# A change to a kernel

A Trainium2 kernel in raw Bass. Each change is traced through the code before it is run; then its result is given, and at the end why.

## The inputs

The reference program's inputs, by name, type and shape:

~~~text
x: float32 [4096, 128]
adj: float32 [4096, 4096]
L0_gnn_W: float32 [128, 128]
L0_gnn_B: float32 [128]
L1_gnn_gat_W: float32 [3, 128, 128]
L1_gnn_gat_a: float32 [3, 256, 1]
L1_gnn_edge_Wih: float32 [384, 128]
L1_gnn_edge_Whh: float32 [384, 128]
L1_gnn_edge_bih: float32 [384]
L1_gnn_edge_bhh: float32 [384]
L1_gnn_node_Wih: float32 [384, 128]
L1_gnn_node_Whh: float32 [384, 128]
L1_gnn_node_bih: float32 [384]
L1_gnn_node_bhh: float32 [384]
~~~

## The kernel

This version passes the check below. Parts that the changes do not touch are left out, as marked.

~~~python
from contextlib import ExitStack
import concourse.bass as bass
from concourse import mybir
F32 = mybir.dt.float32
BF16 = mybir.dt.bfloat16
FP8 = mybir.dt.float8e4
U32 = mybir.dt.uint32
I32 = mybir.dt.int32
U8 = mybir.dt.uint8
ALU = mybir.AluOpType
ACT = mybir.ActivationFunctionType
AX = mybir.AxisListType.X
P = 128
N = 4096
NT = N // P
SEG = 4
SEGW = N // SEG
CAND = 8 * SEG
# ... lines 19 to 22 left out
RANK, KEY, VAL, OWN = 0, CAND, 2 * CAND, 3 * CAND
BASE, MID = OWN + 1, OWN + 2
PAY = OWN + 8
# ... lines 26 to 39 left out
class Chain:
    def __init__(self, eng, sem):
        self.eng, self.sem, self.n = eng, sem, 0
# ... lines 43 to 45 left out
    def mark(self, ins):
        self.n += 1
        ins.then_inc(self.sem, 1)
    def wait(self):
        self.eng.wait_ge(self.sem, self.n)
    def link(self, ins):
        self.mark(ins)
        self.wait()
# ... lines 54 to 75 left out
def build(nc, d, out):
# ... lines 77 to 82 left out
    with root:
        def sb(name, shape, dt, ctx=root):
            return ctx.enter_context(nc.sbuf_tensor(name, shape, dt))
        def ps(name, shape, dt, ctx=root):
            return ctx.enter_context(nc.psum_tensor(name, shape, dt))
        def sem(name, ctx):
            return root.enter_context(nc.semaphore(name))
# ... lines 90 to 98 left out
        m["segoff"] = sb("segoff", [P, CAND], F32)
# ... lines 100 to 102 left out
        m["before"] = sb("before", [P, P], F32)
# ... lines 104 to 165 left out
def constants(nc, ctx, sb, sem, m, bufs, d):
    oi = sb("own_i", [P, 1], I32, ctx)
    si = sb("segoff_i", [P, CAND], I32, ctx)
# ... lines 169 to 187 left out
    def _(pool):
# ... lines 189 to 207 left out
        pool.affine_select(out=m["before"][:, :], in_=m["before"][:, :], compare_op=ALU.is_gt, fill=0.0,
                           base=0, pattern=[[1, P]], channel_multiplier=-1)
        pool.affine_select(out=m["center"][:, :], in_=m["center"][:, :], compare_op=ALU.is_gt, fill=0.0,
# ... lines 211 to 218 left out
    def _(dve):
# ... lines 220 to 226 left out
        dve.tensor_scalar(past[:, :], m["edge1"][:, :], float(HALF_EDGES + 1), -float(HALF_EDGES), ALU.is_gt, ALU.mult)
# ... lines 228 to 243 left out
    S = sb("S", [P, 2, WINDOWS, HALF], F32, ctx)
    flat_g = G[:, :, :, :].rearrange("p b c y -> p (b c y)")
    flat_s = S[:, :, :, :].rearrange("p b v i -> p (b v i)")
    bufs = {"G": G, "S": S, "W0": flat_s[:, 0:SUM], "B0": flat_s[:, SUM:2 * SUM]}
    bufs["gw"], bufs["gwT"] = (flat_g[:, i * HEADS * P:(i + 1) * HEADS * P].rearrange("p (k c) -> p k c", c=P)
                               for i in range(2))
    bufs["a6"] = flat_g[0:2 * HEADS, 6 * P:7 * P]
    bufs["a6T"] = flat_g[:, 7 * P:7 * P + 2 * HEADS]
    bufs["s_adj"] = [sem(f"s_adj{b}", ctx) for b in range(2)]
    bufs["s_part"] = [sem(f"s_x_part{i}", ctx) for i in range(4)]
    bufs["s_w0"] = sem("s_load0", ctx)
    return bufs
def extract(nc, ctx, sb, ps, sem, m, bufs, d, table_d, padded_d, msg_d):
    FOUR = 4
    NG = NT // FOUR
    TINY = 1e-15
    ROOT = float(P) ** 0.5
    adj_d = d["adj"]
    G, S = bufs["G"], bufs["S"]
    W0, B0, gw, gwT, a6, a6T = (bufs[n] for n in ("W0", "B0", "gw", "gwT", "a6", "a6T"))
    w = gru_weights(m)
    msg = m["A"][:, N:N + NT * SUM].rearrange("p (t c) -> p t c", c=SUM)
    X = half_of(m, 1).rearrange("p (t c) -> p t c", c=P)
    sg = sb("sg", [P, 2, SEGW], BF16, ctx)
    SD = sb("SD", [P, 2, P], F32, ctx)
    mt = sb("mt", [P, 2, SUM], F32, ctx)
    pos = sb("pos", [P, CAND], U32, ctx)
    posf = sb("posf", [P, CAND], F32, ctx)
    there = sb("there", [P, CAND], F32, ctx)
    zero = sb("zero", [P, CAND], F32, ctx)
    pay = sb("pay", [P, 2, PAY], F32, ctx)
    Q = sb("Q", [P, EDGES], F32, ctx)
    eo = sb("eo", [P, CHUNKS, KEPT], F32, ctx)
    kv = sb("kv", [P, CHUNKS, 2, KEPT], F32, ctx)
    idx = sb("idx", [P, 2, CHUNKS], U32, ctx)
    z = sb("z", [P, 2, CHUNKS + 1], F32, ctx)
    q = sb("q", [P, 2, CHUNKS + 1], F32, ctx)
    e = sb("e", [P, 2, CHUNKS + 1], F32, ctx)
    wt = sb("wt", [P, 2, CHUNKS + 1], F32, ctx)
    negm = sb("negm", [P, 2], F32, ctx)
    rstd = sb("rstd1", [P, 2], F32, ctx)
    shift = sb("shift1", [P, 2], F32, ctx)
    junk = sb("junk", [P, P], BF16, ctx)
    hrow = sb("hrow", [P, 2, P], F32, ctx)
    WA = sb("WA", [P, 2 * HEADS], F32, ctx)
    none = sb("none", [1, ROW], F32, ctx)
    badrow = sb("badrow", [P, 1], F32, ctx)
    psT = ps("psT", [P, 2, SEGW], BF16, ctx)
    psE = ps("psE", [P, 2, 512], F32, ctx)
    psB = ps("psB", [P, 512], F32, ctx)
    psY = ps("psY", [P, 2, 512], F32, ctx)
    psH = ps("psH1", [P, 512], F32, ctx)
    psTf = psT[:, :, :].rearrange("p b j -> p (b j)").bitcast(F32).rearrange("p (b j) -> p b j", b=2)
    psV = psH[:, P:P + NT * 2 * HEADS].rearrange("p (t k) -> p t k", k=2 * HEADS)
    pa, pwa, pbias = psB[:, 16:22], psB[:, 24:30], psE[:, 0, 0:8]
    s_adj, s_part, s_w0 = bufs["s_adj"], bufs["s_part"], bufs["s_w0"]
    s_xt, s_xc, s_mp, s_ms, s_mst = (sem(n, ctx) for n in ("s_xt", "s_xc", "s_mp", "s_ms", "s_mst"))
    s_we, s_at, s_ac, s_wo, s_wac = (sem(n, ctx) for n in ("s_we", "s_at", "s_ac", "s_wo", "s_wac"))
    s_x = [sem(f"s_x{b}", ctx) for b in range(2)]
    s_tab = [sem(f"s_tab{b}", ctx) for b in range(2)]
# ... lines 304 to 313 stand in the diff
    s_gv, s_gp, s_ga, s_gt, s_gs = m["gates"]
    weight_names = [("L1_gnn_edge_Wih", "ih", 0), ("L1_gnn_node_Wih", "ih", 1),
                    ("L1_gnn_edge_Whh", "hh", 0), ("L1_gnn_node_Whh", "hh", 1)]
    raw, bi, bh, bsum = w["raw"], w["bi"], w["bh"], w["bsum"]
    bias_loads = []
    for j, gru in enumerate(("edge", "node")):
        of_x = d[f"L1_gnn_{gru}_bih"].rearrange("(g p) -> g p", p=P)
        of_h = d[f"L1_gnn_{gru}_bhh"].rearrange("(g p) -> g p", p=P)
        bias_loads += [(bi[4 * j:4 * j + 3, :], of_x), (bh[4 * j:4 * j + 2, :], of_h[0:2, :]),
                       (bh[4 * j + 3:4 * j + 4, :], of_h[2:3, :])]
    block = ctx.enter_context(nc.Block())
    def has(t, lag):
        return not early(t, lag) and not over(t, NT + lag)
    @block.sync
    def _(sp):
        for g in range(NG):
            sp.wait_ge(s_ms, g + 1)
            sp.dma_start(msg_d[g * FOUR * P:(g + 1) * FOUR * P, :].rearrange("(t p) c -> p t c", p=P),
                         msg[:, g * FOUR:(g + 1) * FOUR, :]).then_inc(s_mst, 16)
        sp.wait_ge(s_mst, 16 * NG)
        for t in range(1, NT + 5):
            if t < NT:
                if t >= 2:
                    sp.wait_ge(s_scan, t - 1)
                    sp.wait_ge(s_sign, SEG * (t - 1))
                load_rows(sp, m, bufs, adj_d, t)
            if 2 <= t < NT + 2:
                if t >= 4:
                    sp.wait_ge(s_sum, t - 3)
                sp.dma_start(mt[:, t % 2, :], msg_d[(t - 2) * P:(t - 1) * P, :]).then_inc(s_x[t % 2], 16)
            if t >= 5:
                u = t - 5
                sp.wait_ge(s_h, u + 1)
                sp.dma_start(table_d[u * P:(u + 1) * P, 0:P], hrow[:, u % 2, :]).then_inc(s_tab[u % 2], 16)
            if t == NT:
                sp.wait_ge(s_scan, NT - 1)
                sp.wait_ge(s_sign, SEG * (NT - 1))
                sp.dma_start(w["gatW"], d["L1_gnn_gat_W"].rearrange("k c e -> c k e")).then_inc(s_wl, 16)
                for i, (n, _, _) in enumerate(weight_names):
                    sp.dma_start(raw[:, i, :, :], d[n].rearrange("(g p) c -> p g c", p=P)).then_inc(s_wl, 16)
            if t == NT + 2:
                sp.wait_ge(s_zero, 1)
                for dst, src in bias_loads:
                    sp.dma_start(dst, src).then_inc(s_bl, 16)
        sp.wait_ge(s_none, 1)
        sp.dma_start(padded_d[N:N + 1, :], none[:, :]).then_inc(s_tab[0], 16)
        sp.wait_ge(s_tab[0], 16 * (NT // 2 + 1))
        sp.wait_ge(s_tab[1], 16 * NT // 2)
    @block.gpsimd
    def _(pool):
        def clear(t, b, h):
            pool.wait_ge(s_adj[b], 32 * (h + 1))
            blk = m["A"][:, bass.ds(b * N + t * P, P)]
            pool.tensor_tensor(blk, blk, m["offdiag"][:, :], ALU.mult).then_inc(s_off, 1)
        def keep_scan(t, b):
            pool.wait_ge(s_pay, t + 1)
            pool.tensor_tensor(m["bm"][:, t, :], pay[:, b, BASE:BASE + 2], m["back"][:, :], ALU.add)
            pool.tensor_copy(m["last"][:, bass.ds(t, 1), :], pay[:, b, VAL + 7:VAL + CAND:8].unsqueeze(1))\
                .then_inc(s_kept, 1)
        def windows(t, b):
# ... lines 374 to 383 left out
        def power(t, b):
            pool.wait_ge(s_var, t + 1)
            if not early(t, 2):
                pool.wait_ge(s_h, t - 1)
# ... lines 388 to 390 left out
            pool.tensor_scalar(shift[:, at], negm[:, at], rstd[:, at], ROOT, ALU.mult, ALU.mult).then_inc(s_shift, 1)
# ... lines 392 to 395 left out
            for c in range(CHUNKS):
                pool.indirect_dma_start(G[:, b, c, :], None, msg_d[:, :],
                                        bass.IndirectOffsetOnAxis(ap=idx[:, b, c:c + 1], axis=0))\
                    .then_inc(s_gath[b], 16)
                if c == 0 and t < NT - 2:
                    clear(t + 2, b, t // 2 + 1)
        def step(t, b, h):
            if t == 0:
                clear(1, 1, 0)
            if has(t, 1):
                keep_scan(t - 1, 1 - b)
            if has(t, 2):
                windows(t - 2, b)
            if has(t, 3):
                power(t - 3, 1 - b)
            if has(t, 1):
                if early(t, 2):
                    pool.wait_ge(s_mst, 16 * NG)
                gather(t - 1, 1 - b)
        clear(0, 0, 0)
        for t in range(NT + 3):
            step(t, t % 2, t // 2)
    @block.vector
    def _(dve):
        ch = Chain(dve, s_ch)
        def step(t, b, h):
            a = 1 - b
            scanned, packed, weighed = not over(t, NT), has(t, 1), has(t, 2)
            ch.restart()
            top, key, rank = (pay[:, b, at:at + CAND] for at in (VAL, KEY, RANK))
            ed = psE[:, a, 0:CHUNKS * SENT].rearrange("p (c y) -> p c y", y=SENT)
            if packed:
                record = m["rec_all"][:, t - 1, :]
                groups = m["rec_all"][:, t - 1, 0:REC * CHUNKS].rearrange("p (g c) -> p g c", c=CHUNKS)
            shape = [P, CHUNKS, KEPT]
            seg = lambda g: m["A"][:, b * N + g * SEGW:b * N + (g + 1) * SEGW]
            best = lambda g: pay[:, b, VAL + 8 * g:VAL + 8 * g + 8]
            find = lambda g: dve.max_index(pos[:, 8 * g:8 * g + 8], best(g), seg(g))
            if scanned:
                dve.wait_ge(s_off, t + 1)
                if not early(t, 2):
                    dve.wait_ge(s_kept, t - 1)
                dve.sem_inc(s_gv, 1)
                dve.max(best(0), seg(0))
            if weighed:
                dve.wait_ge(s_exp, t - 1)
                if not early(t, 4):
                    dve.wait_ge(s_prod, t - 3)
                    dve.wait_ge(s_dg, t - 3)
                dve.sem_inc(s_gv, 1)
                dve.scalar_tensor_tensor(wt[:, b, :], z[:, b, :], 1.0, e[:, b, :], ALU.is_lt, ALU.mult)\
                    .then_inc(s_wt, 1)
            if scanned:
                dve.max(best(1), seg(1))
                dve.max(best(2), seg(2))
            if packed:
                dve.wait_ge(s_edge, t)
                dve.sem_inc(s_gv, 1)
                ch.mark(dve.tensor_tensor(eo[:, :, :], ed[:, :, ERANK:ERANK + KEPT], spread(m["edge1"][:, :], 2, shape),
# ... lines 455 to 477 stand in the diff
                    dve.wait_ge(s_sum, t - 2)
                    dve.sem_inc(s_gv, 1)
# ... lines 480 to 497 stand in the diff
                dve.tensor_scalar(Q[:, :], Q[:, :], posf[:, CAND - 1:CAND], None, ALU.is_lt)
                dve.tensor_tensor(key, pos[:, :], m["segoff"][:, :], ALU.add).then_inc(s_pay, 1)
        ch.link(dve.memset(pay[:, :, :], 0.0))
        dve.memset(zero[:, :], 0.0)
        dve.memset(none[:, :], 0.0).then_inc(s_none, 1)
        for b in range(2):
            ch.mark(dve.tensor_copy(pay[:, b, OWN:OWN + 1], m["own"][:, :]))
        ch.wait()
        dve.wait_ge(s_w0, 64)
        dve.tensor_reduce(W0[:, P:SUM], W0[:, 0:P], AX, ALU.add)
        dve.tensor_reduce(B0[:, P:SUM], B0[:, 0:P], AX, ALU.add).then_inc(s_we, 1)
        dve.wait_ge(s_at, 1)
        dve.tensor_copy(a6T, pa)
        dve.tensor_copy(gwT, psH[:, 0:HEADS * P].rearrange("p (k c) -> p k c", c=P)).then_inc(s_ac, 1)
        dve.wait_ge(s_wo, 1)
        dve.tensor_copy(WA[:, :].rearrange("p (g k) -> p k g", g=2), pwa.rearrange("p (k g) -> p k g", g=2))\
            .then_inc(s_wac, 1)
        dve.wait_ge(s_we, 1)
        for g in range(NG):
            dve.wait_ge(s_mp, g + 1)
            dve.wait_ge(s_xt, min(g + 2, NG))
            bank = psTf if g % 2 else psY[:, :, :]
            dve.tensor_tensor(msg[:, g * FOUR:(g + 1) * FOUR, :].rearrange("p (i j) c -> p i j c", j=2),
                              bank[:, :, 0:2 * SUM].rearrange("p i (j c) -> p i j c", c=SUM),
                              spread(spread(B0, 1, [P, 2, SUM]), 1, [P, 2, 2, SUM]), ALU.add).then_inc(s_ms, 1)
        all_steps(dve, step, 2)
        ch.restart()
        dve.wait_ge(s_mask, NT * SEG)
        dve.memset(bi, 0.0)
        dve.memset(bh, 0.0).then_inc(s_zero, 1)
        flat = Q[:, 0:NT * 6].rearrange("p (a t) -> p a t", t=NT)
        bad, sgs, cnt = flat[:, 0:4, :], flat[:, 4, :], flat[:, 5, :]
        dve.wait_ge(s_edge, NT)
        dve.wait_ge(s_kept, NT)
        ch.mark(dve.tensor_reduce(sgs, m["signs"][:, :, :], AX, ALU.add))
        ch.mark(dve.tensor_scalar(cnt, m["bm"][:, :, 1], -1.0, 3.0, ALU.mult, ALU.add))
        ch.mark(dve.tensor_tensor(bad[:, 2, :], m["bm"][:, :, 0], m["bm"][:, :, 1], ALU.add))
        ch.link(dve.tensor_reduce(bad[:, 3, :], m["last"][:, :, :], AX, ALU.max))
        ch.link(dve.scalar_tensor_tensor(cnt, m["bm"][:, :, 0], -2.0, cnt, ALU.mult, ALU.add))
        dve.tensor_tensor(bad[:, 0, :], sgs, cnt, ALU.not_equal)
        dve.tensor_scalar(bad[:, 1, :], cnt, float(SLOTS), None, ALU.is_gt)
        dve.tensor_scalar(bad[:, 2, :], bad[:, 2, :], 2.0 - HALF_EDGES, None, ALU.is_lt)
        ch.link(dve.tensor_scalar(bad[:, 3, :], bad[:, 3, :], 0.0, None, ALU.is_gt))
        dve.tensor_reduce(badrow[:, :], Q[:, 0:4 * NT], AX, ALU.add).then_inc(s_bad, 1)
        for i, s in ((0, s_wt1), (2, s_wt2)):
            dve.wait_ge(s, 1)
            key = weight_names[i][1]
            dve.tensor_copy(w[key], psTf[:, :, 0:3 * P]).then_inc(s_wc, 1)
        dve.wait_ge(s_bl, 16 * len(bias_loads))
        dve.tensor_tensor(bsum, bi, bh, ALU.add).then_inc(s_bias, 1)
        dve.wait_ge(s_bt, 1)
        columns = pbias.rearrange("p (j g) -> p j g", g=4)
        ch.link(dve.tensor_scalar(m["bias8"][:, :, :], columns, 0.5, None, ALU.mult))
        dve.tensor_copy(m["bias8"][:, :, 2:3], columns[:, :, 2:3])
        dve.wait_ge(s_cntd, 1)
        dve.tensor_scalar(m["flag"][:, :], psB[0:1, 48:49], 1.0, None, ALU.min)
        dve.wait_ge(s_v, NT)
        dve.tensor_copy(m["V"][:, :, :], psV)
    @block.scalar
    def _(act):
# ... lines 558 to 561 left out
        def sign(t, b, g):
# ... lines 563 to 566 left out
            act.sem_inc(s_ga, 1)
            act.activation(sg[:, g % 2, :], m["A"][:, b * N + g * SEGW:b * N + (g + 1) * SEGW], ACT.Sign,
                           accum_out=m["signs"][:, t, g:g + 1]).then_inc(s_sign, 1)
        def keep(t, g):
            act.wait_ge(s_turn, SEG * t + g + 1)
            act.sem_inc(s_ga, 1)
            act.activation(m["maskT"][:, 8 * g:8 * g + 8, bass.ds(t * P, P)],
                           psT[:, g % 2, :].rearrange("p (j i) -> p j i", i=P), ACT.Copy,
                           scale=float(FP8_ONE)).then_inc(s_mask, 1)
        def expo(t, b):
            act.wait_ge(s_q, t + 1)
            act.sem_inc(s_ga, 1)
            act.activation(e[:, b, :], q[:, b, :], ACT.Square, bias=m["minus"][:, :]).then_inc(s_sq, 1)
            act.wait_ge(s_sq, t + 1)
            act.sem_inc(s_ga, 1)
            act.activation(e[:, b, :], e[:, b, :], ACT.Exp, scale=-2.0).then_inc(s_exp, 1)
        def diagonal(t, b):
            act.wait_ge(s_wt, t + 1)
            if not early(t, 2):
                act.wait_ge(s_sum, t - 1)
            act.sem_inc(s_ga, 1)
            act.activation(SD[:, b, :], m["ident"][:, :], ACT.Copy, scale=wt[:, b, CHUNKS:CHUNKS + 1])\
                .then_inc(s_dg, 1)
        def spread_of(t, b):
            act.wait_ge(s_sum, t + 1)
            if not early(t, 2):
                act.wait_ge(s_shift, t - 1)
            act.sem_inc(s_ga, 1)
            act.activation(negm[:, b:b + 1], psY[:, b, P:SUM], ACT.Copy, scale=-1.0 / (P * ROOT)).then_inc(s_neg, 1)
            act.wait_ge(s_neg, t + 1)
            act.sem_inc(s_ga, 1)
            act.activation(junk[:, :], psY[:, b, 0:P], ACT.Square, bias=negm[:, b:b + 1], scale=1.0 / ROOT,
                           accum_out=rstd[:, b:b + 1]).then_inc(s_var, 1)
        def normalise(t, b, stored):
            act.wait_ge(s_shift, t + 1)
            if not early(t, 2):
                act.wait_ge(s_tab[b], 16 * stored)
                act.wait_ge(s_ht, t - 1)
            act.sem_inc(s_ga, 1)
            act.activation(hrow[:, b, :], psY[:, b, 0:P], ACT.Identity, bias=shift[:, b:b + 1],
                           scale=rstd[:, b:b + 1]).then_inc(s_h, 1)
        def keep_h(t):
            act.wait_ge(s_ht, t + 1)
            act.sem_inc(s_ga, 1)
            act.activation(m["yT"][:, t, :], psH[:, 0:P], ACT.Copy).then_inc(s_htc, 1)
        def step(t, b, h):
            scanned = not over(t, NT)
            if scanned:
                sign(t, b, 0)
                if not early(t, 1):
                    keep(t - 1, 3)
            elif not over(t, NT + 1):
                keep(t - 1, 3)
            if has(t, 4):
                normalise(t - 4, b, h - 2)
            if has(t, 2):
                diagonal(t - 2, b)
            if scanned:
                sign(t, b, 1)
                keep(t, 0)
            if has(t, 3):
                spread_of(t - 3, 1 - b)
            if scanned:
                sign(t, b, 2)
                keep(t, 1)
            if has(t, 5):
# ... lines 633 to 638 stand in the diff
                act.activation(Q[:, :], m["iota"][:, :], ACT.Abs, bias=pay[:, b, MID:MID + 1],
                               scale=2.0).then_inc(s_dist, 1)
            if has(t, 1):
                expo(t - 1, 1 - b)
        all_steps(act, step, 5)
    @block.tensor
    def _(pe):
        pe.wait_ge(s_w0, 64)
        for k in range(HEADS):
            pe.transpose(psH[:, k * P:(k + 1) * P], gw[:, k, :], m["ident"][:, :])
        pe.transpose(pa, a6, m["ident"][0:2 * HEADS, 0:2 * HEADS]).then_inc(s_at, 1)
        pe.wait_ge(s_ac, 1)
        for k in range(HEADS):
            last = pe.matmul(pwa[:, 2 * k:2 * k + 2], gwT[:, k, :], a6T[:, 2 * k:2 * k + 2], start=True, stop=True)
        last.then_inc(s_wo, 1)
        def message(g):
            pe.wait_ge(s_xc, g + 1)
            if g >= 2:
                pe.wait_ge(s_ms, g - 1)
            bank = psTf if g % 2 else psY[:, :, :]
            for j in range(FOUR):
                at = (j % 2) * SUM
                last = pe.matmul(bank[:, j // 2, at:at + SUM], m["yT"][:, g * FOUR + j, :], W0, start=True, stop=True)
            last.then_inc(s_mp, 1)
        pe.wait_ge(s_we, 1)
        for g in range(NG):
            if g % 2 == 0:
                pe.wait_ge(s_part[g // 2], 16)
            if g >= 2:
                pe.wait_ge(s_xc, g - 1)
            for j in range(FOUR):
                last = pe.transpose(psE[:, g % 2, j * P:(j + 1) * P], X[:, g * FOUR + j, :], m["ident"][:, :])
            last.then_inc(s_xt, 1)
            if g:
                message(g - 1)
        message(NG - 1)
        pe.wait_ge(s_ms, NG)
        pe.wait_ge(s_wac, 1)
        def turn(t, g):
            pe.wait_ge(s_sign, SEG * t + g + 1)
            if not (t == 0 and g < 2):
                pe.wait_ge(s_mask, SEG * t + g - 1)
            for j in range(8):
                last = pe.transpose(psT[:, g % 2, j * P:(j + 1) * P], sg[:, g % 2, j * P:(j + 1) * P],
                                    m["identb"][:, :])
            last.then_inc(s_turn, 1)
        def place_edges(t):
            pe.wait_ge(s_cnt, t + 1)
            pe.matmul(psB[:, 0:1], m["before"][:, :], posf[:, CAND - 1:CAND], start=True, stop=True)
            pe.matmul(psB[:, 1:2], m["center"][:, :], posf[:, CAND - 1:CAND], start=True, stop=True)\
                .then_inc(s_base, 1)
        def hand_over(t, b):
            pe.wait_ge(s_pay, t + 1)
            for c in range(CHUNKS):
                last = pe.matmul(psE[:, b, c * SENT:(c + 1) * SENT].rearrange("p (g y) -> p g y", y=7),
                                 Q[:, c * P:(c + 1) * P],
                                 pay[:, b, :].rearrange("p (g y) -> p g y", y=8)[:, :, 0:7], start=True, stop=True)
            last.then_inc(s_edge, 1)
        def total(t, b, h):
            pe.wait_ge(s_prod, t + 1)
            pe.wait_ge(s_dg, t + 1)
            pe.wait_ge(s_gath[b], 16 * CHUNKS * (h + 1))
            pe.wait_ge(s_x[b], 16 * (h + 1))
            if not early(t, 2):
                pe.wait_ge(s_h, t - 1)
            out = psY[:, b, 0:SUM]
            pe.matmul(out, m["yT"][:, t, :], m["eye"][:, :], start=True, stop=False)
            pe.matmul(out, SD[:, b, :], mt[:, b, :], start=False, stop=False)
            for v in range(WINDOWS):
                side = v // (WINDOWS // 2)
                last = pe.matmul(psY[side * HALF:(side + 1) * HALF, b, 0:SUM], S[:, b, v, :], G[:, b, v - side, :],
                                 start=False, stop=(v % 3 == 2))
            last.then_inc(s_sum, 1)
        def turn_h(t, b):
            pe.wait_ge(s_h, t + 1)
            pe.transpose(psH[:, 0:P], hrow[:, b, :], m["ident"][:, :]).then_inc(s_ht, 1)
        def values(t):
            pe.wait_ge(s_htc, t + 1)
            pe.matmul(psV[:, t, :], m["yT"][:, t, :], WA[:, :], start=True, stop=True).then_inc(s_v, 1)
        def step(t, b, h):
            if has(t, 1):
                hand_over(t - 1, 1 - b)
            if has(t, 6):
                values(t - 6)
            if has(t, 5):
                turn_h(t - 5, 1 - b)
            if t < NT:
# ... lines 726 to 735 stand in the diff
        pe.wait_ge(s_mask, NT * SEG)
        pe.wait_ge(s_wl, 16 * 5)
        for n, s in ((0, s_wt1), (2, s_wt2)):
            if n:
                pe.wait_ge(s_wc, 1)
            for i in range(2):
                for g in range(3):
                    last = pe.transpose(psTf[:, i, g * P:(g + 1) * P], raw[:, n + i, g, :], m["ident"][:, :])
            last.then_inc(s, 1)
        pe.wait_ge(s_bias, 1)
        pe.transpose(pbias, bsum[0:8, :], m["ident"][0:8, 0:8]).then_inc(s_bt, 1)
        pe.wait_ge(s_bad, 1)
        pe.matmul(psB[0:1, 48:49], badrow[:, :], m["ones"][:, 0:1], start=True, stop=True).then_inc(s_cntd, 1)
    return w
def first_norm_dense(nc, root, ctx, sb, ps, sem, m, d, table_d, padded_d):
    FOUR = 4
    NG = NT // FOUR
    w = {}
    w["W0"] = sb("W0_fd", [P, P], F32, root)
    w["gatW"] = sb("gatW_fd", [P, HEADS, P], F32, root)
    w["ih"] = sb("ihT_fd", [P, 2, 3 * P], F32, root)
    w["hh"] = sb("hhT_fd", [P, 2, 3 * P], F32, root)
    w["bias3"] = sb("bias3_fd", [3, 2, 4 * P], BF16, root)
    w["ones3"] = sb("ones3_fd", [3, P], BF16, root)
    w["bias8"] = sb("bias8_fd", [P, 2, 4], F32, root)
    w["V"] = sb("V_fd", [P, NT, 2 * HEADS], F32, root)
    w["H"] = half_of(m, 1).rearrange("p (t c) -> p t c", c=P)
    w["mv"] = sb("mv_all_fd", [P, NT, 2], F32, root)
    w["rstd"] = sb("rstd_fd", [P, NT], F32, root)
    s_var, s_sd = sem("s_var_fd", ctx), sem("s_sd_fd", ctx)
    bias_d = nc.dram_tensor("bias_rows", (3, 8 * P), BF16).ap()
    B0 = sb("B0_fd", [P, P], F32, ctx)
    WA = sb("WA_fd", [P, 2 * HEADS], F32, ctx)
    a6 = sb("a6_fd", [2 * HEADS, P], F32, ctx)
    a6T = sb("a6T_fd", [P, 2 * HEADS], F32, ctx)
    gwT = sb("gwT_fd", [P, HEADS, P], F32, ctx)
    raw = half_of(m, 0)[:, 0:12 * P].rearrange("p (i g c) -> p i g c", g=3, c=P)
    bi = sb("bi_fd", [8, P], F32, ctx)
    bh = sb("bh_fd", [8, P], F32, ctx)
    bsum = sb("bsum_fd", [8, P], F32, ctx)
    parts = sb("bias_parts_fd", [8, 3, P], BF16, ctx)
    H = w["H"]
    hT = m["yT"]
    yb = sb("yb_fd", [P, 2, FOUR, P], F32, ctx)
    none = sb("none_fd", [1, ROW], F32, ctx)
    st = sb("st_fd", [P, FOUR, 6], F32, ctx)
    mv = sb("mv_fd", [P, FOUR, 2], F32, ctx)
    psM = ps("psM_fd", [P, 2, FOUR, P], F32, ctx)
    pw = ps("pw_fd", [P, 4, 512], F32, ctx)
    pg = ps("pg_fd", [P, 512], F32, ctx)
    small = ps("small_fd", [P, 512], F32, ctx)
    pa, pwa = small[:, 0:2 * HEADS], small[:, 16:16 + 2 * HEADS]
    psV = small[:, 64:64 + NT * 2 * HEADS].rearrange("p (t k) -> p t k", k=2 * HEADS)
    s_w0 = sem("s_load0_fd", ctx)
    s_w = sem("s_load_fd", ctx)
    s_t, s_c, s_o = sem("s_turned_fd", ctx), sem("s_copied_fd", ctx), sem("s_wa_fd", ctx)
    s_wac = sem("s_wac_fd", ctx)
    s_b, s_bc, s_bd = sem("s_bias_fd", ctx), sem("s_bias_chain_fd", ctx), sem("s_bias_moved_fd", ctx)
    s_zero, s_bl = sem("s_zero_fd", ctx), sem("s_bias_loaded_fd", ctx)
    s_x = [sem(f"s_x2{b}_fd", ctx) for b in range(2)]
# ... lines 796 to 799 left out
    s_h = sem("s_h_fd", ctx)
    s_ht = sem("s_ht_fd", ctx)
    s_htc = sem("s_htc_fd", ctx)
    s_v = sem("s_v2_fd", ctx)
# ... lines 804 to 806 left out
    s_ch = sem("s_ch2_fd", ctx)
    s_gv, s_gp, s_ga, s_gt, s_gs = m["gates"]
# ... lines 809 to 826 left out
    def _(sp):
# ... lines 828 to 835 left out
        def store(g, b, h):
            sp.wait_ge(s_h, g + 1)
# ... lines 838 to 863 left out
    def _(act):
        def fetch(g, b, h):
            if not early(g, 2):
                act.wait_ge(s_mm, g - 1)
                act.sem_inc(s_ga, 1)
            act.activation(yb[:, b, :, :], m["yT"][:, bass.ds(g * FOUR, FOUR), :], ACT.Copy).then_inc(s_yb, 1)
        all_groups(act, fetch)
        def copy(g, b, h):
            act.wait_ge(s_ht, g + 1)
            act.sem_inc(s_ga, 1)
            act.activation(hT[:, bass.ds(g * FOUR, FOUR), :], psM[:, b, :, :], ACT.Copy).then_inc(s_htc, 1)
        all_groups(act, copy)
    @block.tensor
    def _(pe):
# ... lines 878 to 901 left out
        def turn(g, b):
            pe.wait_ge(s_h, g + 1)
            if not early(g, 2):
                pe.wait_ge(s_htc, g - 1)
# ... lines 906 to 908 left out
            last.then_inc(s_ht, 1)
        def values(g, b):
            pe.wait_ge(s_htc, g + 1)
# ... lines 912 to 914 left out
            last.then_inc(s_v, 1)
# ... lines 916 to 924 left out
    def _(dve):
        ch = Chain(dve, s_ch)
# ... lines 927 to 931 left out
        def biased(g, b, h):
            dve.wait_ge(s_x[b], 16 * (h + 1))
            dve.sem_inc(s_gv, 1)
# ... lines 935 to 939 left out
        def rows(g, b, h, last_one=False):
# ... lines 941 to 943 left out
            dve.sem_inc(s_gv, 1)
            four = H[:, bass.ds(g * FOUR, FOUR), :]
            ch.mark(dve.tensor_tensor(four, psM[:, b, :, :], four, ALU.add))
            if not last_one:
                biased(g + 1, 1 - b, h + b)
            ch.wait()
# ... lines 950 to 952 left out
            ch.link(last)
            for j in range(FOUR):
                last = dve.bn_aggr(mv[:, j, :], st[:, j, :])
            ch.link(last)
# ... lines 957 to 968 left out
        bias.link(dve.tensor_tensor(bi[:, :], bi[:, :], bh[:, :], ALU.add))
        for j in range(3):
            bias.link(dve.tensor_copy(parts[:, j, :], bi[:, :]))
            if j < 2:
                bias.link(dve.tensor_tensor(bi[:, :], bi[:, :], parts[:, j, :], ALU.subtract))
# ... lines 974 to 978 left out
        def normalise(g, b, h):
# ... lines 980 to 983 left out
            last.then_inc(s_h, 1)
# ... lines 985 to 987 left out
        dve.wait_ge(s_v, NG)
# ... lines 989 to 991 left out
        bias.link(dve.tensor_scalar(w["bias8"][:, :, :], columns, 0.5, None, ALU.mult))
# ... lines 993 to 1005 left out
def logits(nc, ctx, sb, ps, sem, m, w, e, table_d):
# ... lines 1007 to 1037 left out
    def _(dve):
        ch = Chain(dve, s_c3)
        dve.memset(parts[:, :, M9:WIDE], 0.0)
        ch.link(dve.tensor_copy(rest[:, :, :], w["V"][:, :, 0:HEADS]))
        for j in range(3):
            part = parts[:, :, j * HEADS:(j + 1) * HEADS]
            ch.link(dve.tensor_copy(part, rest[:, :, :]))
            if j < 2:
                ch.link(dve.tensor_tensor(rest[:, :, :], rest[:, :, :], part, ALU.subtract))
# ... lines 1047 to 1050 left out
        ch.mark(dve.tensor_scalar(none[:, :, :], record(RKEY), 0.0, float(N + 1), ALU.is_equal, ALU.mult))
        ch.mark(dve.tensor_scalar(cnt[:, :], bm[:, :, 1], -1.0, 3.0, ALU.mult, ALU.add))
        ch.mark(dve.tensor_tensor(slots[:, :, :], spread(m["edge1"][:, :], 1, [P, NT, CHUNKS]), record(RBASE),
# ... lines 1054 to 1057 left out
        ch.wait()
        ch.mark(dve.scalar_tensor_tensor(cnt[:, :], bm[:, :, 0], -2.0, cnt[:, :], ALU.mult, ALU.add))
# ... lines 1060 to 1063 left out
        ch.wait()
        ch.link(dve.tensor_scalar(e["half"][:, :], cnt[:, :], 0.5, None, ALU.mult))
        ch.link(dve.tensor_tensor(e["nb"][:, :, :], spread(m["halves"][:, :], 1, [P, NT, SLOTS]),
                                  spread(e["half"][:, :], 2, [P, NT, SLOTS]), ALU.is_lt))
        dve.tensor_scalar(e["nb"][:, :, :], e["nb"][:, :, :], -1.0, BIG, ALU.add, ALU.mult)
        for r in range(ROUNDS):
            dve.wait_ge(s_l, r + 1)
            ch.link(dve.tensor_copy(lg[:, r, :, :].rearrange("p (q s) k -> p s q k", s=SUB), psL[r][:, :, :, :]))
# ... lines 1072 to 1127 left out
class Gru:
    def __init__(self, tag, ctx, place, ps, sem, m, w, hb, supT, s_h, s_supc):
        self.m, self.w, self.hb, self.supT = m, w, hb, supT
        self.s_h, self.s_supc = s_h, s_supc
        self.s_gv, self.s_gp, self.s_ga, self.s_gt, self.s_gs = m["gates"]
# ... lines 1133 to 1146 left out
        self.s_ht = sem("s_ht3" + tag, ctx)
        self.s_htc = sem("s_htc3" + tag, ctx)
# ... lines 1149 to 1158 left out
    def turn_h(self, pe, t, b, landed):
        pe.wait_ge(self.s_h[b], landed)
# ... lines 1161 to 1163 left out
        pe.transpose(self.psH, self.hb[:, b, :], self.m["ident"][:, :]).then_inc(self.s_ht, 1)
    def copy_h(self, act, t, b):
        act.wait_ge(self.s_ht, t + 1)
        act.sem_inc(self.s_ga, 1)
        act.activation(self.hT[:, b, :], self.psH, ACT.Copy).then_inc(self.s_htc, 1)
    def support(self, pe, t, b):
        pe.wait_ge(self.s_supc, t + 1)
        pe.wait_ge(self.s_htc, t + 1)
# ... lines 1172 to 1176 left out
    def copy_support(self, act, t, b):
        act.wait_ge(self.s_ns, t + 1)
        act.sem_inc(self.s_ga, 1)
        act.activation(self.nsT[:, b, :], self.psN, ACT.Copy, scale=1.0 / HEADS).then_inc(self.s_nsc, 1)
    def from_h(self, pe, t, b, read=None):
# ... lines 1182 to 1184 left out
        pe.wait_ge(self.s_htc, t + 1)
# ... lines 1186 to 1198 left out
    def tanh_rz(self, act, t, b):
        act.wait_ge(self.s_gru, t + 1)
        act.sem_inc(self.s_ga, 1)
        act.activation(self.g1[:, b, :, :], self.psG[:, b, :, 0:2 * P], ACT.Tanh, scale=0.5).then_inc(self.s_g1, 1)
    def tanh_n(self, act, t, b):
        act.wait_ge(self.s_nn, t + 1)
        act.sem_inc(self.s_ga, 1)
        act.activation(self.nt[:, b, :, :], self.nn[:, b, :, :], ACT.Tanh).then_inc(self.s_nt, 1)
    def n_input(self, dve, ch, t, b, part):
        nn, psG = self.nn[:, b], self.psG[:, b]
        if part == 0:
            dve.wait_ge(self.s_g1, t + 1)
            dve.sem_inc(self.s_gv, 1)
            ch.mark(dve.scalar_tensor_tensor(nn[:, :, :], self.g1[:, b, :, 0:P], 1.0, psG[:, :, 3 * P:4 * P],
                                             ALU.add, ALU.mult))
        elif part == 1:
            ch.wait()
            dve.scalar_tensor_tensor(nn[:, :, :], nn[:, :, :], 0.5, psG[:, :, 2 * P:3 * P],
                                     ALU.mult, ALU.add).then_inc(self.s_nn, 1)
    def blend(self, dve, ch, t, b, landed, part):
        m, w, hb = self.m, self.w, self.hb
        g1, nt, df, oo, st, mv = self.g1[:, b], self.nt[:, b], self.df, self.oo, self.st, self.mv[:, b, :]
        if part == 0:
            dve.wait_ge(self.s_nt, t + 1)
            dve.wait_ge(self.s_h[b], landed)
            dve.sem_inc(self.s_gv, 1)
            ch.mark(dve.tensor_tensor(df[:, :, :], spread(hb[:, b, :], 1, [P, 2, P]), nt[:, :, :], ALU.subtract))
            return
        ch.wait()
        if part == 1:
            ch.mark(dve.scalar_tensor_tensor(df[:, :, :], g1[:, :, P:2 * P], 1.0, df[:, :, :], ALU.add, ALU.mult))
        elif part == 2:
            ch.mark(dve.scalar_tensor_tensor(df[:, :, :], df[:, :, :], 0.5, nt[:, :, :], ALU.mult, ALU.add))
        elif part == 3:
            ch.mark(dve.tensor_tensor(oo[:, :], df[:, 0, :], df[:, 1, :], ALU.add))
        elif part == 4:
            ch.mark(dve.scalar_tensor_tensor(w["H"][:, t, :], oo[:, :], m["rec_all"][:, t, RECS - 1:RECS],
                                             hb[:, b, :], ALU.mult, ALU.add))
        elif part == 5:
            dve.sem_inc(self.s_res, 1)
            ch.mark(dve.bn_stats(st[:, :], w["H"][:, t, :]))
        elif part == 6:
            ch.mark(dve.bn_aggr(mv, st[:, :]))
# ... lines 1242 to 1248 left out
    def normalise(self, dve, t, b):
        dve.wait_ge(self.s_root, t + 1)
        dve.sem_inc(self.s_gv, 1)
        dve.tensor_scalar(self.w["H"][:, t, :], self.w["H"][:, t, :], self.mv[:, b, 0:1], self.root[:, b, :],
                          ALU.subtract, ALU.mult).then_inc(self.s_out, 1)
def attention(nc, ctx, sb, ps, sem, m, w, e, padded_d, out):
# ... lines 1255 to 1310 left out
    (s_hot, s_eo, s_l, s_lgt, s_p, s_pn, s_me, s_mr, s_le, s_pe, s_cf, s_s0, s_sup,
     s_supc, s_dist, s_near, s_stored, s_ch) = (sem(n + "3", ctx) for n in names)
    names = ("s_ns", "s_nsc", "s_r", "s_z", "s_in", "s_hn", "s_gr", "s_gz", "s_hnb", "s_na", "s_nn", "s_nt", "s_ee",
             "s_o", "s_tr", "s_fin", "s_var", "s_root", "s_shift", "s_rows")
    (s_ns, s_nsc, s_r, s_z, s_in, s_hn, s_gr, s_gz, s_hnb, s_na, s_nn, s_nt, s_ee,
     s_o, s_tr, s_fin, s_var, s_root, s_shift, s_rows) = (sem(n + "4", ctx) for n in names)
# ... lines 1317 to 1359 left out
    def _(dve):
        ch = Chain(dve, s_ch)
# ... lines 1362 to 1380 left out
        def softmax(t, part):
            b = t % 2
            if part == 0:
                dve.wait_ge(s_l, t + 1)
                ch.mark(dve.tensor_tensor(L[:, b, :, :],
                                          psL[:, 0:HEADS * SLOTS].rearrange("p (k s) -> p k s", s=SLOTS),
                                          spread(e["nb"][:, t, :], 1, by_head), ALU.add))
            elif part == 1:
                ch.wait()
                ch.mark(dve.tensor_reduce(mrd[:, b, 0:HEADS], L[:, b, :, :], AX, ALU.max))
            elif part == 2:
                ch.wait()
                dve.tensor_tensor(L[:, b, :, :], L[:, b, :, :], spread(mrd[:, b, 0:HEADS], 2, by_head),
                                  ALU.subtract).then_inc(s_lgt, 1)
            elif part == 3:
                dve.wait_ge(s_p, t + 1)
                ch.mark(dve.tensor_reduce(den[:, b, :], E[:, b, :, :], AX, ALU.add))
            elif part == 4:
                ch.wait()
                ch.mark(dve.reciprocal(mrd[:, b, HEADS:2 * HEADS], den[:, b, :]))
        def split(t, part):
            b = t % 2
            ch.wait()
            if part == 0:
                if t >= 2:
                    dve.wait_ge(s_me, t - 1)
                ch.mark(dve.tensor_copy(parts[b][:, 0, :], mrd[:, b, :]))
            elif part == 1:
                ch.mark(dve.tensor_tensor(rest[:, b, :], mrd[:, b, :], parts[b][:, 0, :], ALU.subtract))
            elif part == 2:
                ch.mark(dve.tensor_copy(parts[b][:, 1, :], rest[:, b, :]))
# ... lines 1412 to 1416 left out
        def coefficients(t, part):
# ... lines 1418 to 1427 left out
            elif part == 2:
                ch.mark(dve.tensor_tensor(edges_of(vr, b), me[:, :, HEADS:2 * HEADS],
                                          spread(m["rec_all"][:, t, RVAL * C:(RVAL + 1) * C], 2, [P, C, HEADS]),
                                          ALU.mult))
            elif part == 3:
                dve.wait_ge(s_pe, t + 1)
                ch.wait()
                ch.mark(dve.tensor_tensor(coef[:, b, :], pe3[:, b, :], vr[:, b, :], ALU.mult))
            elif part == 4:
                if t >= 2:
                    dve.wait_ge(s_sup, t - 1)
                ch.wait()
# ... lines 1440 to 1460 left out
        def blend(k, j, part):
            n = width(k)
            if part == 0:
                dve.wait_ge(s_nt, nth(k, j))
                ch.mark(dve.tensor_tensor(df[:, j, 0:n], h_of(k), nt[:, j, 0:n], ALU.subtract))
            else:
                dve.wait_ge(s_gz, nth(k, j))
                ch.wait()
                dve.scalar_tensor_tensor(df[:, j, 0:n], gz[:, j, 0:n], 1.0, df[:, j, 0:n], ALU.add, ALU.mult)\
                    .then_inc(s_ee, 1)
        def collect(k, part):
            n = width(k)
            if part == 0:
                ch.mark(dve.tensor_tensor(total[:, 0:n], nt[:, 0, 0:n], nt[:, 1, 0:n], ALU.add))
            elif part == 1:
                dve.wait_ge(s_ee, nth(k, 1))
                ch.mark(dve.tensor_tensor(both[:, 0:n], df[:, 0, 0:n], df[:, 1, 0:n], ALU.add))
            else:
                if k:
                    dve.wait_ge(s_tr, k)
                ch.wait()
                dve.scalar_tensor_tensor(oT[:, 0:n], both[:, 0:n], 0.5, total[:, 0:n], ALU.mult, ALU.add)\
                    .then_inc(s_o, 1)
        def rows_of(k, i, part):
            a, n = batches[k]
            h = H[:, a + i, :]
            if part == 0:
# ... lines 1488 to 1490 left out
                ch.mark(last)
            elif part == 1:
                ch.wait()
                ch.mark(dve.bn_stats(st[:, i, :], h))
            else:
                ch.wait()
                ch.mark(dve.bn_aggr(mv[:, k % 4, i, :], st[:, i, :]))
        def pair(k, first):
# ... lines 1499 to 1503 left out
            if first + 2 >= n and here:
                ch.wait()
                dve.tensor_scalar(rt[:, k % 4, 0:n], mv[:, k % 4, 0:n, 1], EPS, None, ALU.add).then_inc(s_var, 1)
        def shifts(k):
# ... lines 1508 to 1511 left out
            dve.scalar_tensor_tensor(shift[:, k % 4, 0:n], mv[:, k % 4, 0:n, 0], -1.0, rt[:, k % 4, 0:n],
                                     ALU.mult, ALU.mult).then_inc(s_shift, 1)
# ... lines 1514 to 1593 left out
    def _(act):
# ... lines 1595 to 1646 left out
        def normalise(k):
            a, n = batches[k]
            act.wait_ge(s_shift, k + 1)
# ... lines 1650 to 1792 left out
class DenseSum:
    def __init__(self, tag, ctx, place, ps, sem, m, s_ga, s_gt):
        self.m, self.s_ga, self.s_gt = m, s_ga, s_gt
# ... lines 1796 to 1810 left out
    def copy(self, act, n):
        for c in range(NT // 4):
            act.wait_ge(self.s_turned, n * (NT // 4) + c + 1)
            act.sem_inc(self.s_ga, 1)
            act.activation(self.T[:, :, :], self.psT[:, :, :], ACT.Copy).then_inc(self.s_copied, 1)
def weights_dense(nc, ctx, sb, ps, sem, m, x_d, adj_d):
    place = carve(m["maskT"][:, :, :].rearrange("p a b -> p (a b)"))
    A, B, X = place(N), place(N), place(NT, P)
    s_x, s_a, s_q, s_e, s_wt, s_sum, s_y, s_ch = (
        sem(n + "_wd", ctx) for n in ("x", "a", "q", "e", "wt", "sum", "y", "ch"))
    s_gv, s_gp, s_ga, s_gt, s_gs = m["gates"]
    ds = DenseSum("wd", ctx, place, ps, sem, m, s_ga, s_gt)
# ... lines 1823 to 1836 left out
    def _(dve):
        ch = Chain(dve, s_ch)
        def weigh(t):
            ch.restart()
            dve.wait_ge(s_a, 16 * (t + 1))
            dve.sem_inc(s_gv, 1)
            ch.link(dve.tensor_scalar(B[:, :], A[:, :], 0.0, 2.0, ALU.is_equal, ALU.mult))
            ch.link(dve.tensor_tensor(A[:, :], A[:, :], B[:, :], ALU.add))
            ch.link(dve.reciprocal(B[:, :], A[:, :]))
            ch.link(dve.tensor_scalar(B[:, :], B[:, :], -1.0, None, ALU.add))
            dve.tensor_tensor(B[:, :], B[:, :], B[:, :], ALU.mult).then_inc(s_q, 1)
            dve.wait_ge(s_e, t + 1)
            dve.sem_inc(s_gv, 1)
            ch.link(dve.scalar_tensor_tensor(A[:, :], A[:, :], 1.0, B[:, :], ALU.is_lt, ALU.mult))
            ch.link(dve.tensor_reduce(m["wsum"][:, bass.ds(t, 1)], A[:, :], AX, ALU.add))
# ... lines 1852 to 1854 left out
    def _(act):
        def step(t):
            act.wait_ge(s_q, t + 1)
            act.sem_inc(s_ga, 1)
# ... lines 1859 to 1861 left out
            act.sem_inc(s_ga, 1)
# ... lines 1863 to 1875 left out
def logits_dense(nc, ctx, sb, ps, sem, m, w, adj_d, logit_d):
# ... lines 1877 to 1881 left out
    s_a, s_m, s_u, s_e6, s_t, s_tc, s_out, s_ch = (
        sem(n + "_ld", ctx) for n in ("a", "m", "u", "e6", "t", "tc", "out", "ch"))
    s_gv, s_gp, s_ga, s_gt, s_gs = m["gates"]
    ds = DenseSum("ld", ctx, place, ps, sem, m, s_ga, s_gt)
# ... lines 1886 to 1900 left out
    def _(dve):
        ch = Chain(dve, s_ch)
        def step(t):
            ch.restart()
            dve.wait_ge(s_a, 16 * (t + 1))
            dve.sem_inc(s_gv, 1)
            blk = A[:, bass.ds(t * P, P)]
            ch.link(dve.tensor_tensor(blk, blk, m["offdiag"][:, :], ALU.mult))
            dve.tensor_scalar(Mp[:, :], A[:, :], 0.0, None, ALU.is_gt)
            dve.tensor_scalar(Mm[:, :], A[:, :], 0.0, None, ALU.is_lt).then_inc(s_m, 1)
            dve.wait_ge(s_u, t + 1)
            dve.sem_inc(s_gv, 1)
            ch.link(dve.tensor_copy(up[:, :, :], psU[:, :, 0:K2]))
            ch.link(dve.tensor_tensor(e6[:, 0:HEADS], up[:, 0, 0:HEADS], up[:, 1, HEADS:K2], ALU.add))
            ch.link(dve.tensor_tensor(e6[:, HEADS:K2], up[:, 1, 0:HEADS], up[:, 0, HEADS:K2], ALU.add))
# ... lines 1916 to 1918 left out
    def _(act):
        def step(t):
# ... lines 1921 to 1923 left out
            act.sem_inc(s_ga, 1)
# ... lines 1925 to 1941 left out
def attention_dense(nc, ctx, sb, ps, sem, m, w, adj_d, table_d, logit_d, out):
# ... lines 1943 to 1952 left out
    s_all, s_h0, s_a, s_el, s_m, s_lk, s_lg, s_ex, s_s, s_sum, s_supc, s_stored, s_ch = (
        sem(n + "_ad", ctx) for n in ("all", "h0", "a", "el", "m", "lk", "lg", "ex", "s", "sum", "supc", "st", "ch"))
    s_gv, s_gp, s_ga, s_gt, s_gs = m["gates"]
    ds = DenseSum("ad", ctx, place, ps, sem, m, s_ga, s_gt)
# ... lines 1957 to 1981 left out
    def _(dve):
        ch = Chain(dve, s_ch)
        def step(t):
            ch.restart()
            dve.wait_ge(s_a, 16 * (t + 1))
            dve.sem_inc(s_gv, 1)
            blk = A[:, bass.ds(t * P, P)]
            ch.link(dve.tensor_tensor(blk, blk, m["offdiag"][:, :], ALU.mult))
            dve.tensor_scalar(Mp[:, :], A[:, :], 0.0, None, ALU.is_gt)
            ch.link(dve.tensor_scalar(Mm[:, :], A[:, :], 0.0, None, ALU.is_lt))
            dve.sem_inc(s_m, 1)
            for k in range(HEADS):
# ... lines 1994 to 1996 left out
                dve.sem_inc(s_gv, 1)
                ch.link(dve.memset(L[:, :], -BIG))
                ch.link(dve.copy_predicated(L[:, :], Mp[:, :].bitcast(I32), Ep[:, :]))
                ch.link(dve.copy_predicated(L[:, :], Mm[:, :].bitcast(I32), Em[:, :]))
                dve.sem_inc(s_lk, 1)
                ch.link(dve.tensor_reduce(mx[:, :], L[:, :], AX, ALU.max))
                ch.link(dve.tensor_scalar(L[:, :], L[:, :], mx[:, :], None, ALU.subtract))
                dve.sem_inc(s_lg, 1)
                dve.wait_ge(s_ex, HEADS * t + k + 1)
                dve.sem_inc(s_gv, 1)
                ch.link(dve.reciprocal(den[:, :], den[:, :]))
                ch.link(dve.scalar_tensor_tensor(L[:, :], L[:, :], den[:, :], A[:, :], ALU.mult, ALU.mult))
# ... lines 2009 to 2016 left out
    def _(act):
        def step(t):
            gru.copy_h(act, t, 0)
            ds.copy(act, K4 * t)
            for k in range(HEADS):
                act.wait_ge(s_lg, HEADS * t + k + 1)
                act.sem_inc(s_ga, 1)
# ... lines 2024 to 2026 left out
            act.sem_inc(s_ga, 1)
# ... lines 2028 to 2066 left out
~~~

## The check

Each version is built for the chip and then run in the instruction-level simulator with its race detector on. The run must end, and the outputs must be finite and agree with the reference within bounds. A version can fail by a data race, a semaphore race, a deadlock, NaN or inf, wrong values, a read of memory that it has not written, or a refusal by the build. The simulator fills memory that was never written with NaN and refuses most reads of bytes that still belong to an earlier tile.

## Change 1, to the kernel above

~~~diff
--- before.py
+++ after.py
@@ -304,10 +304,10 @@
     s_gath = [sem(f"s_gath{b}", ctx) for b in range(2)]
     names = ("s_off", "s_wt", "s_mid", "s_dist", "s_scan", "s_sign", "s_turn", "s_mask", "s_cnt", "s_base", "s_pay",
              "s_edge", "s_idx", "s_q", "s_sq", "s_exp", "s_prod", "s_sum", "s_dg", "s_kept", "s_neg", "s_var", "s_rs",
-             "s_shift", "s_h", "s_ht", "s_htc", "s_v", "s_chain")
+             "s_shift", "s_h", "s_ht", "s_htc", "s_v", "s_chain", "s_top", "s_there")
     (s_off, s_wt, s_mid, s_dist, s_scan, s_sign, s_turn, s_mask, s_cnt, s_base, s_pay,
      s_edge, s_idx, s_q, s_sq, s_exp, s_prod, s_sum, s_dg, s_kept, s_neg, s_var, s_rs,
-     s_shift, s_h, s_ht, s_htc, s_v, s_ch) = (sem(n + "1", ctx) for n in names)
+     s_shift, s_h, s_ht, s_htc, s_v, s_ch, s_top, s_there) = (sem(n + "1", ctx) for n in names)
     names = ("s_zero", "s_none", "s_wl", "s_wt1", "s_wt2", "s_wc", "s_bl", "s_bias", "s_bc", "s_bt", "s_bad", "s_cntd")
     (s_zero, s_none, s_wl, s_wt1, s_wt2, s_wc, s_bl, s_bias, s_bc, s_bt, s_bad, s_cntd) = (
         sem(n + "w", ctx) for n in names)
@@ -455,23 +455,24 @@
                                           ALU.is_equal))
                 dve.tensor_copy(groups[:, RROW:RBASE + 1, :].rearrange("p g c -> p c g"), ed[:, :, EOWN:EOWN + 2])
             if scanned:
-                ch.mark(dve.max(best(3), seg(3)))
-            if scanned or packed:
+                dve.max(best(3), seg(3)).then_inc(s_top, 1)
+            if packed:
                 ch.wait()
-            if scanned:
-                ch.link(dve.tensor_scalar(there[:, :], top, 0.0, None, ALU.is_gt))
-            if packed:
                 ch.mark(dve.tensor_tensor(kv[:, :, :, :], ed[:, :, EKEY:EKEY + 2 * KEPT].rearrange(
                     "p c (g q) -> p c g q", g=2), spread(eo[:, :, :], 2, [P, CHUNKS, 2, KEPT]), ALU.mult))
             if scanned:
-                dve.tensor_tensor_scan(posf[:, :], there[:, :], zero[:, :], 0.0, ALU.add, ALU.add).then_inc(s_cnt, 1)
+                dve.wait_ge(s_top, t + 1)
+                dve.sem_inc(s_gv, 1)
                 find(0)
-            ch.wait()
             if packed:
+                ch.wait()
                 ch.mark(dve.tensor_reduce(groups[:, RKEY:RVAL + 1:RVAL, :].rearrange("p g c -> p c g"),
                                           kv[:, :, :, :], AX, ALU.add))
             if scanned:
                 find(1)
+                dve.wait_ge(s_there, t + 1)
+                dve.sem_inc(s_gv, 1)
+                dve.tensor_tensor_scan(posf[:, :], there[:, :], zero[:, :], 0.0, ALU.add, ALU.add).then_inc(s_cnt, 1)
             if packed:
                 ch.wait()
                 if not early(t, 3):
@@ -480,18 +481,19 @@
                 dve.tensor_scalar(idx[:, a, :], groups[:, RKEY, :], -1.0, 0.0, ALU.add, ALU.max).then_inc(s_idx, 1)
                 ch.mark(dve.tensor_scalar(z[:, a, :], record[:, RVAL * CHUNKS:RECS], TINY, None, ALU.max))
             if scanned:
+                find(2)
                 dve.wait_ge(s_base, t + 1)
                 dve.sem_inc(s_gv, 1)
                 dve.tensor_tensor(pay[:, b, BASE:MID + 1], psB[:, 0:2], m["shifted"][:, :], ALU.add).then_inc(s_mid, 1)
-                find(2)
             if packed:
                 ch.wait()
                 dve.reciprocal(q[:, a, :], z[:, a, :]).then_inc(s_q, 1)
             if scanned:
+                ch.mark(find(3))
                 dve.wait_ge(s_mid, t + 1)
                 dve.sem_inc(s_gv, 1)
                 dve.scalar_tensor_tensor(rank, posf[:, :], pay[:, b, BASE:BASE + 1], there[:, :], ALU.add, ALU.mult)
-                ch.link(find(3))
+                ch.wait()
                 dve.sem_inc(s_scan, 1)
                 dve.wait_ge(s_dist, t + 1)
                 dve.sem_inc(s_gv, 1)
@@ -633,6 +635,9 @@
                 keep_h(t - 5)
             if scanned:
                 sign(t, b, 3)
+                act.wait_ge(s_top, t + 1)
+                act.sem_inc(s_ga, 1)
+                act.activation(there[:, :], pay[:, b, VAL:VAL + CAND], ACT.Sign).then_inc(s_there, 1)
                 keep(t, 2)
                 act.wait_ge(s_mid, t + 1)
                 act.sem_inc(s_ga, 1)
@@ -726,10 +731,10 @@
                 turn(t, 0)
                 turn(t, 1)
                 turn(t, 2)
-                place_edges(t)
             if has(t, 2):
                 total(t - 2, b, h - 1)
             if t < NT:
+                place_edges(t)
                 turn(t, 3)
         for t in range(NT + 6):
             step(t, t % 2, t // 2)
~~~

### Trace

**Step 1, the hunks in order.**
1. Semaphore names: `s_top` and `s_there` are added in the same order in both tuples, 29 names becoming 31.
2. DVE, first part: `max(best(3))` increments `s_top`. The DVE write of `there` is gone, the common `ch.wait()` now sits under `packed`, and `find(0)` waits on `s_top`. The scan into `posf` moves after `find(1)` and waits on `s_there`.
3. DVE, second part: `find(2)` goes ahead of the `s_base` wait. `find(3)` is marked ahead of `rank`, and a `ch.wait()` follows `rank`.
4. ACT: after `sign(t, b, 3)` it writes `there` from `pay[:, b, VAL:VAL + CAND]` with `ACT.Sign`, and increments `s_there`.
5. PE: `place_edges(t)` moves from before `total(t - 2)` to after it and before `turn(t, 3)`; it touches `psB[:, 0:2]`, `s_cnt` and `s_base`.

**Step 2, does ACT see all of the tops?** The four maxes run in order on DVE, and only `best(3)` carries `.then_inc(s_top, 1)`. The Trainium skill gives VectorE a strict FIFO queue, and an engine-attached increment fires on completion, so the value t+1 means `best(0)` to `best(3)` of step t have landed. For t=0 ACT waits for 1, for t=15 it waits for 16, for t=31 it waits for 32. There is one increment per scanned step and `scanned` covers t=0..31, so the counts match.

**Step 3, the finds.** `max_index` reads `best(g)`, which the same engine wrote. That skill warns that such a read needs a semaphore. `dve.wait_ge(s_top, t + 1)` stands before `find(0)` and covers all four finds. At t=0, where `packed` is false, no chain wait precedes it, and `s_top` alone is enough.

**Step 4, is `there` overwritten under a reader?** ACT writes it once per step. The readers are the scan and `rank`, both on DVE in step t. The scan waits for `s_there` ≥ t+1. `rank` comes later behind the same wait. The next write, in ACT step t+1, needs `s_top` ≥ t+2, which comes from `max(best(3))` of DVE step t+1, queued after `rank(t)`. A stronger path exists as well: `key(t)` gives `s_pay`, PE's hand-over gives `s_edge`, and DVE waits `s_edge` ≥ t+1 before that max. The single buffer is therefore ordered.

**Step 5, `pay` under ACT's new read.** The next write of `pay[:, b, VAL...]` is the maxes of step t+2. DVE passed `wait_ge(s_there, t + 1)` in step t, so the read was over. `mid` and `rank` write other columns.

**Step 6, `posf`, `zero` and `psB`.** `zero` was set before the setup's `ch.wait()`, which covers it by order. Scan(t+1) rewrites `posf` after mid(t), which waited for `s_base` ≥ t+1, so the matmuls of `place_edges(t)` had finished reading. `rank` reads `posf` after `wait_ge(s_mid, t + 1)`, and mid follows the scan. In bank `psB`, `place_edges(t+1)` needs `s_cnt` ≥ t+2 from the scan queued after mid(t), so DVE and PE do not meet in the bank.

**Step 7, the chain.** In a middle step, say t=10, the marks are eo, kv, the reduce, z and `find(3)`. Each of the first four is waited before its reader: kv behind the eo wait, the reduce behind the kv wait, idx and z behind the reduce wait, the reciprocal behind the z wait. The z wait precedes the `find(3)` mark. At t=0 only `find(3)` is marked, then waited. At t=32 `scanned` is false and eo, kv, the reduce and z are all waited. The body of `restart` is left out, but no mark is outstanding when a step ends, so a clear there would meet no open increment.

**Step 8, does `s_scan` now promise too little?** `ch.wait()` proves `find(3)` and, in order, the earlier finds, but not `rank`. SP's waits on `s_scan` protect `m["A"]`, and `rank` does not touch A. The readers of `rank` wait on `s_pay`, attached to `key`, which is queued after it. `key` reads all of `pos`, and the chain wait on `find(3)` covers that.

**Step 9, can the PE move close a cycle?** At t=10, mid(10) now needs total(8). total(8) asks for `s_prod` ≥ 9, `s_dg` ≥ 9, the gather of 8, the `mt` load of 8 and `s_h` ≥ 7.
- wt(8) is issued in DVE step 10 before the `s_base` wait; its exp is from ACT step 9.
- diagonal(8) is in ACT step 10 ahead of `sign(…, 1)`, so ahead of the new `s_top` wait. normalise(6) precedes it and needs `s_shift` 7, from pool step 9.
- gather(8) is in pool step 9, with idx from DVE step 9.
- `mt` of 8 is issued in SP step 10, behind `s_scan` ≥ 9 and `s_sum` ≥ 7, both of step 9 or earlier.
- windows(8) is in pool step 10 after keep_scan(9), which needs `s_pay` 10 from DVE step 9. Most of its body is left out, so its other waits cannot be read.

DVE's own `s_sum` wait at t=10 is for 8, which is total(7) in PE step 9. No printed edge comes back from mid(10).

**Step 10, the ACT detour.** `there(10)` needs max3(10), which needs hand_over(9), at the head of PE step 10. `sign(10, 3)` precedes it; its hidden wait plausibly concerns turn(10, 1), issued before total. Then keep(10, 2) needs turn(10, 2), also before total and before `place_edges`. turn(10, 3) needs `s_mask` ≥ 42, that is keep(10, 1), earlier on ACT. At t=2, total(0) needs gather(0) from pool step 1, which itself needs only idx of DVE step 1. No cycle there either.

**Step 11, Q.** ACT writes Q after `s_mid` ≥ t+1. That follows `place_edges(t)`, which PE issues after hand_over(t-1) in program order, and the skill says matmuls complete in order. The reader of Q is finished.

**Step 12, are the values the same?** `is_gt 0` yields 1 or 0; Sign also yields -1 for a negative top. A negative top needs fewer than eight entries ≥ 0 among a segment's 1024, which a sparse row does not have. In a row full of negatives `signs` is hugely negative while at most 32 tops count, so `not_equal` still flags the row for the dense route. Sign of zero is already relied on by the `signs` count.

**Step 13, legality and space.** SBUF fp32 in and out on ACT is allowed, and Sign is already used. No tile is added. Two semaphores are added to the 256 on the core, of which some are reserved, and both are entered in `root`; the total cannot be formed because many lists are left out. `s_rs` and `s_bc` show no use in the printed lines, which hints at slack without proving it.

**Step 14, weighing.** Nothing printed breaks. The riskiest new access is ACT's overwrite of the single `there` while `rank` of the previous step may read it; `act.wait_ge(s_top, t + 1)` closes it. What stays open is the hidden waits in `windows` and the semaphore total. The forecast is a pass.

Verdict before the run: it passes the check (chance of passing: 87 in 100).

### Result

The version passed the check. It also gave the right result on a Trainium2 chip.

## Why change 1 passed

A near version failed with a data race:

~~~text
RaceCondition: Single-core race (core 0)
READ(pay) without proper synchronization with prior op WRITE(pay) which is DVE instruction #31, but this READ is only synchronized with DVE instructions through #28.
Prior Instruction I-1573 : DVE Max out=[dt.float32@pay_set+64:[[208, 128], [1, 8]]] in=[dt.float32@A_set:[[8224, 128], [1, 1024]]] 
Current Instruction I-1577 : DVE MaxIndex out=[dt.uint32@pos_set:[[32, 128], [1, 8]]] in=[dt.float32@pay_set+64:[[208, 128], [1, 8]], dt.float32@A_set:[[8224, 128], [1, 1024]]] 
~~~

From that version to this one:

~~~diff
--- before.py
+++ after.py
@@ -462,4 +462,6 @@
                     "p c (g q) -> p c g q", g=2), spread(eo[:, :, :], 2, [P, CHUNKS, 2, KEPT]), ALU.mult))
             if scanned:
+                dve.wait_ge(s_top, t + 1)
+                dve.sem_inc(s_gv, 1)
                 find(0)
             if packed:
~~~

The easiest place to break is the first scanned step, where `find(0)` reads `best(0)` that DVE has just written. In the kernel before the change, `ch.mark(dve.max(best(3), seg(3)))` and the `ch.wait()` under `scanned or packed` covered that. The change takes the mark away and puts the wait under `if packed:`, so at t=0 no chain wait remains between the maxes and `find(0)`. What protects the read now is `dve.wait_ge(s_top, t + 1)`. `s_top` is raised on completion of the last of four in-order maxes, so it covers all four finds.

The near version lacks that wait and its `dve.sem_inc(s_gv, 1)`. Its message names the Max into `pay_set+64` as DVE #31 and a MaxIndex reading it with synchronization only through #28. With `VAL` = 64 and `A_set` at offset 0, the pair is `best(0)` and `find(0)` with b = 0, likely t=0. In later steps the wait on the eo mark follows `best(0)` to `best(2)` in order.

The rule comes from the VectorE skill page and the message: queue order on DVE does not make a same-engine read after write safe. ACT's overwrite of the single `there` is ordered too, since it waits for a max queued behind the previous `rank`.

The trace in hindsight. The forecast was right. Step 3 decided it: at t=0 "no chain wait precedes it, and `s_top` alone is enough", which the near version's message confirms. One sentence of step 10 is false: gather(0) does not need "only idx of DVE step 1". In pool step 1 it also stands behind keep_scan(0), which waits for `s_pay` 1, and behind `pool.wait_ge(s_mst, 16 * NG)`. Both come from earlier work, so the conclusion of no cycle is unaffected. Recounted, `s_top` 32 at t=31, `s_mask` 42 and `s_sum` 8 at t=10 all hold. Step 9 could not read the left-out waits in `windows`, step 10 guessed at the hidden wait in `sign`, and step 13 could not total the semaphores; the pass settles these, as no deadlock or refusal occurred. Step 12 argues only for "a row full of negatives"; one negative segment beside positive ones is not treated, and whether such an input was tried is not shown. The chip result comes from the separate chip run.

To carry over. When a shared chain wait on VectorE is narrowed to one branch, check the first trip where that branch is false: each read of a result the same engine has just written still needs a wait on a completion increment at or after its producer, or an explicit drain.
